# Building of the degree-count one-hots in the second graph layer: engine assignment, its semaphores, and the place of the running maximum in the vector engine's turn

A Trainium2 kernel in raw Bass, reviewed for correctness before it was run.

## The reference

~~~python
import numpy as np
import jax
import jax.numpy as jnp
def _softmax(x, axis=-1):
    return jax.nn.softmax(x, axis=axis)
def _gelu(x):
    return jax.nn.gelu(x, approximate=True)
def _silu(x):
    return jax.nn.silu(x)
def _sigmoid(x):
    return jax.nn.sigmoid(x)
def _layernorm(x, axis=-1, eps=1e-05):
    m = jnp.mean(x, axis=axis, keepdims=True)
    v = jnp.var(x, axis=axis, keepdims=True)
    return (x - m) / jnp.sqrt(v + eps)
def _scatter_add(tgt, idx, src, axis=0):
    return tgt.at[idx].add(src)
def _segment_sum(src, seg, n):
    return jax.ops.segment_sum(src, seg, n)
kernel_name = 'mk_gnn_resnorm_d2_gnn_r32_68e6a0'
def setup_inputs(seed: int=0):
    np.random.seed(seed)
    _w = jnp.asarray
    def _rec_inputs():
        import jax
        import jax.numpy as jnp
        _gk = jax.random.key(seed)
        x = -0.000202 + 1 * jax.random.normal(jax.random.fold_in(_gk, 1), (3125, 128), jnp.float32)
        src = jax.random.randint(jax.random.fold_in(_gk, 2), (100000,), 0, 3125, jnp.int32)
        dst = jnp.minimum((3125 * jax.random.uniform(jax.random.fold_in(_gk, 3), (100000,)) ** 2.0).astype(jnp.int32), 99999)
        _o = jnp.argsort(dst, stable=True)
        src = src[_o]
        dst = dst[_o]
        edge_type_8 = jax.random.randint(jax.random.fold_in(_gk, 12), (100000,), 0, 8, jnp.int32)
        return (x, src, dst, edge_type_8)
    x, src, dst, edge_type_8 = _rec_inputs()
    def _L0_gnn_setup():
        import jax, jax.numpy as jnp
        import numpy as np
        N_NODES = 50000
        N_EDGES = 15625
        F_DIM = 128
        N_REL = 8
        N_LAYERS = 2
        NEG_SLOPE = 0.2
        def _segment_softmax(logits, seg, num_segments):
            m = jax.ops.segment_max(logits, seg, num_segments=num_segments)
            m = jax.lax.stop_gradient(m)
            e = jnp.exp(logits - m[seg])
            denom = jax.ops.segment_sum(e, seg, num_segments=num_segments)
            return e / (denom[seg] + 1e-16)
        def _rgat_layer(h, src, dst, edge_type, W, q, k, b):
            n = h.shape[0]
            xw = jnp.einsum('nf,rfg->rng', h, W)
            out_j = xw[edge_type, src]
            out_i = xw[edge_type, dst]
            logits = jax.nn.leaky_relu((out_i @ q + out_j @ k)[:, 0], NEG_SLOPE)
            alpha = _segment_softmax(logits, dst, n)
            agg = jax.ops.segment_sum(alpha[:, None] * out_j, dst, num_segments=n)
            return agg + b
        key = jax.random.key(seed)
        ks = jax.random.split(key, 6)
        x = jax.random.normal(ks[0], (N_NODES, F_DIM), dtype=jnp.float32)
        edge_index = jax.random.randint(ks[1], (2, N_EDGES), 0, N_NODES)
        edge_type = jax.random.randint(ks[2], (N_EDGES,), 0, N_REL)
        W = jax.random.normal(ks[3], (N_LAYERS, N_REL, F_DIM, F_DIM), dtype=jnp.float32) * (1.0 / np.sqrt(F_DIM)).astype(np.float32)
        att_q = jax.random.normal(ks[4], (N_LAYERS, F_DIM, 1), dtype=jnp.float32) * 0.1
        att_k = jax.random.normal(ks[5], (N_LAYERS, F_DIM, 1), dtype=jnp.float32) * 0.1
        bias = jnp.zeros((N_LAYERS, F_DIM), dtype=jnp.float32)
        return {'x': x, 'W': W, 'att_q': att_q, 'att_k': att_k, 'bias': bias, 'edge_index': edge_index, 'edge_type': edge_type}
    _L0_gnn_all = _L0_gnn_setup()
    _L0_gnn_in = {k: v for k, v in _L0_gnn_all.items() if k in ('W', 'att_q', 'att_k', 'bias')}
    del _L0_gnn_all
    def _L1_gnn_setup():
        import jax, jax.numpy as jnp
        import numpy as np
        N_NODES = 50000
        N_EDGES = 25000
        EPS = 1e-05
        def _gcn_norm(edge_index, num_nodes):
            loop = jnp.arange(num_nodes, dtype=edge_index.dtype)
            src = jnp.concatenate([edge_index[0], loop])
            dst = jnp.concatenate([edge_index[1], loop])
            deg = jax.ops.segment_sum(jnp.ones_like(dst, dtype=jnp.float32), dst, num_segments=num_nodes)
            dinv = jnp.where(deg > 0, jax.lax.rsqrt(deg), 0.0)
            norm = dinv[src] * dinv[dst]
            return (src, dst, norm)
        def _gcn_conv(x, W, b, src, dst, norm, num_nodes):
            h = x @ W
            msg = h[src] * norm[:, None]
            out = jax.ops.segment_sum(msg, dst, num_segments=num_nodes)
            return out + b
        def _batch_norm(x, gamma, beta):
            mean = jnp.mean(x, axis=0)
            var = jnp.mean((x - mean) ** 2, axis=0)
            return (x - mean) * jax.lax.rsqrt(var + EPS) * gamma + beta
        key = jax.random.key(seed)
        ks = jax.random.split(key, 16)
        s = 0.05
        return {'x': jax.random.uniform(ks[0], (N_NODES, 128), dtype=jnp.float32), 'edge_index': jax.random.randint(ks[1], (2, N_EDGES), 0, N_NODES, dtype=jnp.int32), 'W1': jax.random.normal(ks[2], (128, 256), dtype=jnp.float32) * s, 'b1': jnp.zeros((256,), jnp.float32), 'g1': jnp.ones((256,), jnp.float32), 'beta1': jnp.zeros((256,), jnp.float32), 'W2': jax.random.normal(ks[3], (256, 128), dtype=jnp.float32) * s, 'b2': jnp.zeros((128,), jnp.float32), 'g2': jnp.ones((128,), jnp.float32), 'beta2': jnp.zeros((128,), jnp.float32), 'W3': jax.random.normal(ks[4], (128, 128), dtype=jnp.float32) * s, 'b3': jnp.zeros((128,), jnp.float32), 'g3': jnp.ones((128,), jnp.float32), 'beta3': jnp.zeros((128,), jnp.float32)}
    _L1_gnn_all = _L1_gnn_setup()
    _L1_gnn_in = {k: v for k, v in _L1_gnn_all.items() if k in ('W1', 'b1', 'g1', 'beta1', 'W2', 'b2', 'g2', 'beta2', 'W3', 'b3', 'g3', 'beta3')}
    del _L1_gnn_all
    return {'x': x, 'src': src, 'dst': dst, 'edge_type_8': edge_type_8, 'L0_gnn_W': _L0_gnn_in['W'], 'L0_gnn_att_q': _L0_gnn_in['att_q'], 'L0_gnn_att_k': _L0_gnn_in['att_k'], 'L0_gnn_bias': _L0_gnn_in['bias'], 'L1_gnn_W1': _L1_gnn_in['W1'], 'L1_gnn_b1': _L1_gnn_in['b1'], 'L1_gnn_g1': _L1_gnn_in['g1'], 'L1_gnn_beta1': _L1_gnn_in['beta1'], 'L1_gnn_W2': _L1_gnn_in['W2'], 'L1_gnn_b2': _L1_gnn_in['b2'], 'L1_gnn_g2': _L1_gnn_in['g2'], 'L1_gnn_beta2': _L1_gnn_in['beta2'], 'L1_gnn_W3': _L1_gnn_in['W3'], 'L1_gnn_b3': _L1_gnn_in['b3'], 'L1_gnn_g3': _L1_gnn_in['g3'], 'L1_gnn_beta3': _L1_gnn_in['beta3']}
def reference(x, src, dst, edge_type_8, L0_gnn_W, L0_gnn_att_q, L0_gnn_att_k, L0_gnn_bias, L1_gnn_W1, L1_gnn_b1, L1_gnn_g1, L1_gnn_beta1, L1_gnn_W2, L1_gnn_b2, L1_gnn_g2, L1_gnn_beta2, L1_gnn_W3, L1_gnn_b3, L1_gnn_g3, L1_gnn_beta3):
    import jax
    import jax.numpy as jnp
    def _L0_gnn_ref(x, W, att_q, att_k, bias, edge_index, edge_type):
        import jax, jax.numpy as jnp
        import numpy as np
        N_NODES = 50000
        N_EDGES = 15625
        F_DIM = 128
        N_REL = 8
        N_LAYERS = 2
        NEG_SLOPE = 0.2
        def _segment_softmax(logits, seg, num_segments):
            m = jax.ops.segment_max(logits, seg, num_segments=num_segments)
            m = jax.lax.stop_gradient(m)
            e = jnp.exp(logits - m[seg])
            denom = jax.ops.segment_sum(e, seg, num_segments=num_segments)
            return e / (denom[seg] + 1e-16)
        def _rgat_layer(h, src, dst, edge_type, W, q, k, b):
            n = h.shape[0]
            xw = jnp.einsum('nf,rfg->rng', h, W)
            out_j = xw[edge_type, src]
            out_i = xw[edge_type, dst]
            logits = jax.nn.leaky_relu((out_i @ q + out_j @ k)[:, 0], NEG_SLOPE)
            alpha = _segment_softmax(logits, dst, n)
            agg = jax.ops.segment_sum(alpha[:, None] * out_j, dst, num_segments=n)
            return agg + b
        src, dst = (edge_index[0], edge_index[1])
        h = x
        for l in range(W.shape[0]):
            h = _rgat_layer(h, src, dst, edge_type, W[l], att_q[l], att_k[l], bias[l])
            h = jax.nn.relu(h)
        return h
    def _L1_gnn_ref(x, edge_index, W1, b1, g1, beta1, W2, b2, g2, beta2, W3, b3, g3, beta3):
        import jax, jax.numpy as jnp
        import numpy as np
        N_NODES = 50000
        N_EDGES = 25000
        EPS = 1e-05
        def _gcn_norm(edge_index, num_nodes):
            loop = jnp.arange(num_nodes, dtype=edge_index.dtype)
            src = jnp.concatenate([edge_index[0], loop])
            dst = jnp.concatenate([edge_index[1], loop])
            deg = jax.ops.segment_sum(jnp.ones_like(dst, dtype=jnp.float32), dst, num_segments=num_nodes)
            dinv = jnp.where(deg > 0, jax.lax.rsqrt(deg), 0.0)
            norm = dinv[src] * dinv[dst]
            return (src, dst, norm)
        def _gcn_conv(x, W, b, src, dst, norm, num_nodes):
            h = x @ W
            msg = h[src] * norm[:, None]
            out = jax.ops.segment_sum(msg, dst, num_segments=num_nodes)
            return out + b
        def _batch_norm(x, gamma, beta):
            mean = jnp.mean(x, axis=0)
            var = jnp.mean((x - mean) ** 2, axis=0)
            return (x - mean) * jax.lax.rsqrt(var + EPS) * gamma + beta
        n = x.shape[0]
        src, dst, norm = _gcn_norm(edge_index, n)
        h = _gcn_conv(x, W1, b1, src, dst, norm, n)
        h = _batch_norm(jax.nn.relu(h), g1, beta1)
        h = _gcn_conv(h, W2, b2, src, dst, norm, n)
        h = _batch_norm(jax.nn.relu(h), g2, beta2)
        h = _gcn_conv(h, W3, b3, src, dst, norm, n)
        return _batch_norm(h, g3, beta3)
    edge_index = jnp.stack([src, dst])
    x = _layernorm(x + _L0_gnn_ref(x, L0_gnn_W, L0_gnn_att_q, L0_gnn_att_k, L0_gnn_bias, edge_index, edge_type_8), axis=-1)
    x = _layernorm(x + _L1_gnn_ref(x, edge_index, L1_gnn_W1, L1_gnn_b1, L1_gnn_g1, L1_gnn_beta1, L1_gnn_W2, L1_gnn_b2, L1_gnn_g2, L1_gnn_beta2, L1_gnn_W3, L1_gnn_b3, L1_gnn_g3, L1_gnn_beta3), axis=-1)
    return x
_drawn_inputs = setup_inputs
def setup_inputs(seed=0):
    import zlib
    import numpy as np
    out = dict(_drawn_inputs(seed))
    spreads = {'L0_gnn_bias': (0.0, 0.1),
     'L1_gnn_b1': (0.0, 0.1),
     'L1_gnn_g1': (1.0, 0.2),
     'L1_gnn_beta1': (0.0, 0.1),
     'L1_gnn_b2': (0.0, 0.1),
     'L1_gnn_g2': (1.0, 0.2),
     'L1_gnn_beta2': (0.0, 0.1),
     'L1_gnn_b3': (0.0, 0.1),
     'L1_gnn_g3': (1.0, 0.2),
     'L1_gnn_beta3': (0.0, 0.1)}
    factors = {}
    for name, (base, spread) in spreads.items():
        noise = np.random.default_rng([zlib.crc32(name.encode()), seed]).standard_normal(out[name].shape)
        drawn = base * np.exp(spread * noise) if base else spread * noise
        out[name] = jnp.asarray(drawn.astype(out[name].dtype))
    for name, factor in factors.items():
        out[name] = (out[name] * factor).astype(out[name].dtype)
    return out
~~~

## The kernel before

This version passed the check below.

Parts that the change does not touch are left out, as marked.

~~~python
from collections import namedtuple
from contextlib import ExitStack
import concourse.bass as bass
from concourse import mybir
F32 = mybir.dt.float32
BF16 = mybir.dt.bfloat16
I32 = mybir.dt.int32
ALU = mybir.AluOpType
ACT = mybir.ActivationFunctionType
AX_X = mybir.AxisListType.X
P = 128
EDGE_SPLIT = 125
GROUP = 256
TURN = 8
GATHER_PARTS = 4
WINDOW = 8
TILES_PER_GROUP = 3
COUNT_RING = 8
DIGIT_BITS = 4
DIGITS = 2 ** DIGIT_BITS
MASK_UNIT = 2.0 ** 100
NO_MAX = 1e25
FEW = -1e20
ROWS_RELATION = 24
ROWS = 29
LayerSignals = namedtuple("LayerSignals", "wt wts wqk wqks tr hts mm eva evb aip ait aits staged ais xd fd ld no nd pd cd "
                          "td ptd ud ad kd dd oh oha dist cm rn")
ConvSignals = namedtuple("ConvSignals", "y ud ev tr trs mm act bn mm2 y2")
def at_least(engine, semaphore, value):
    if isinstance(value, int) and value <= 0:
        return
    engine.wait_ge(semaphore, value)
def gnn_kernel(nc, x, src, dst, edge_type, W, att_q, att_k, bias,
               W1, b1, g1, beta1, W2, b2, g2, beta2, W3, b3, g3, beta3, out):
    N, F = x.shape
    E = src.shape[0]
    L, R = W.shape[0], W.shape[1]
    NB = -(-N // P)
    FULL, REST = N // P, N % P
    NP = NB * P
    NG_NEEDED = (E + NB * (GROUP - 1)) // GROUP
    TURNS = -(-NG_NEEDED // TURN)
    NG = TURNS * TURN
    GC = -(-NG // P)
    SLOTS = GC * P
    EP = E + GROUP
    EC = E // EDGE_SPLIT
    ROW = F + 2
    WPB = P // WINDOW
    WINS = NB * WPB
    TILES = TILES_PER_GROUP * NG
    TC = -(-TILES // P)
    KEYS = WINDOW * NB
    SHIFT = 7
    assert E // P + WINS <= TILES and KEYS <= 256
    NCH = [(o, min(512, NP - o)) for o in range(0, NP, 512)]
    EPS_LN = 1e-5
    EPS_BN = 1e-5
    PASSES = -(-(N - 1).bit_length() // DIGIT_BITS)
    assert F == P and E % EDGE_SPLIT == 0 and L == 2 and R == 8 and NG <= SLOTS
    def dram(name, shape, dt):
        return nc.dram_tensor(name, shape, dt, kind="Internal").ap()
# ... lines 63 to 71 left out
    with ExitStack() as ctx:
        def sb(name, shape, dt=F32):
            return ctx.enter_context(nc.sbuf_tensor(name, shape, dt))
        def sem(name):
            return ctx.enter_context(nc.semaphore(name))
        bank = [ctx.enter_context(nc.psum_tensor(f"bank{i}", [P, 512], F32)) for i in range(8)]
        ident = sb("ident", [P, P])
        ident_b = sb("ident_b", [P, P], BF16)
        ones = sb("ones", [P, P])
        iota_row = sb("iota_row", [P, P])
        mask_w = sb("mask_w", [P, P], BF16)
# ... lines 83 to 88 left out
        COUNTS_IN = 3 * WPB * KEYS
# ... lines 90 to 93 left out
        acc = acc_flat.rearrange("p (b c) -> p b c", c=ROW)
        keep, key_col, low_col = (shared[:, ACC + n * TCP:ACC + (n + 1) * TCP] for n in range(3))
        rows_out = shared[:, ACC + 3 * TCP:ACC + 3 * TCP + OUT2].rearrange("p (i r c) -> p i r c", i=2, c=ROW)
        win = acc_flat[:, 0:7 * WINS].rearrange("p (n w) -> p n w", w=WINS)
# ... lines 98 to 132 left out
        srcG, dstG, typG = (work[:, :, :].rearrange("p b f -> p (b f)")[:, n * GC * GROUP:(n + 1) * GC * GROUP].bitcast(
            I32).rearrange("p (c e) -> p c e", c=GC) for n in range(3))
        row_col = sb("row_col", [P, SLOTS, 2], I32)
        blk_row = sb("blk_row", [1, SLOTS + 16], I32)
        fresh = sb("fresh", [P, SLOTS])
        blk_bc = sb("blk_bc", [P, SLOTS + 1])
        deg = sb("deg", [P, NB + 1])
        iota_keys = sb("iota_keys", [P, max(WINS, KEYS)])
        iota_b = sb("iota_b", [P, KEYS], BF16)
        in_window = sb("in_window", [P, WPB])
        tile_id = sb("tile_id", [P, TC])
        win_i = sb("win_i", [P, WINS], I32)
        tile_num = sb("tile_num", [P, 6, TC])
        tile_off = sb("tile_off", [P, TC], I32)
        tile_dest = sb("tile_dest", [P, TC], I32)
        dest_row = sb("dest_row", [1, TC * P], I32)
        oh_low = sb("oh_low", [P, 2 * TILES_PER_GROUP, P], BF16)
        oh_key = sb("oh_key", [P, 2 * TILES_PER_GROUP, KEYS], BF16)
        distance = sb("distance", [P, P], BF16)
        running = sb("running", [P, COUNT_RING, KEYS])
        dinv = sb("dinv", [P, NB])
        Wsb = sb("Wsb", [P, L, R, F])
        WT = sb("WT", [P, 2, F])
        qk = sb("qk", [P, L, 2])
        Wqk = sb("Wqk", [P, 2, R])
        bias_bc = sb("bias_bc", [P, L, F])
        W1sb = sb("W1sb", [P, 2 * F])
        W2sb = sb("W2sb", [P, 2, F])
        W3sb = sb("W3sb", [P, F])
        bn_par = sb("bn_par", [P, 3, 4])
        H1_flat = H1[:, :, :].rearrange("p v n -> p (v n)")
        def tile_array(n, dt=F32):
            a = H1_flat[:, n * TC * P:(n + 1) * TC * P]
            return (a.bitcast(dt) if dt != F32 else a).rearrange("p (c e) -> p c e", e=P)
        srcT, dstT, highT = (tile_array(n, I32) for n in range(3))
        keyT, lowT = (tile_array(n) for n in (3, 4))
        placeT = hT[:, 0:TC * P].rearrange("p (c e) -> p c e", e=P)
# ... lines 170 to 191 left out
        part_id = sb("part_id", [P, 1])
        s_x, s_dst, s_w, s_par, s_lists = sem("s_x"), sem("s_dst"), sem("s_w"), sem("s_par"), sem("s_lists")
        s_zero, s_pad, s_iota = sem("s_zero"), sem("s_pad"), sem("s_iota")
        s_const, s_below, s_start, s_start_sb = sem("s_const"), sem("s_below"), sem("s_start"), sem("s_start_sb")
        s_next, s_ready, s_load, s_number, s_before, s_place, s_moved = (
            sem(n) for n in ("s_next", "s_ready", "s_load", "s_number", "s_before", "s_place", "s_moved"))
        sort_chain, s_record = sem("sort_chain"), sem("s_record")
        scattered = [sem(f"scattered{i}") for i in range(PASSES)]
        s_offs, s_blk, s_blk_st, s_blk_ld = sem("s_offs"), sem("s_blk"), sem("s_blk_st"), sem("s_blk_ld")
        s_groups, s_rows, s_rows_st = sem("s_groups"), sem("s_rows"), sem("s_rows_st")
        s_fG, s_colT, s_col = sem("s_fG"), sem("s_colT"), sem("s_col")
        s_fresh, s_blkf = sem("s_fresh"), sem("s_blkf")
        dve_chain = sem("dve_chain")
        act_chain = sem("act_chain")
        act_turn, pool_turn, dve_turn = sem("act_turn"), sem("pool_turn"), sem("dve_turn")
        s_out = sem("s_out")
        s_win_deg, s_win_n, s_tiles, s_keep, s_keep_bc = (sem(n) for n in ("s_win_deg", "s_win_n", "s_tiles", "s_keep", "s_keep_bc"))
        s_dest_st, s_dest_ld, s_tile_edges, s_keys, s_keyT = (
            sem(n) for n in ("s_dest_st", "s_dest_ld", "s_tile_edges", "s_keys", "s_keyT"))
        counted = [sem(f"counted{i}") for i in range(COUNT_RING)]
        counts_in = [sem(f"counts_in{i}") for i in range(3)]
        sq_req, sq_done = sem("sq_req"), sem("sq_done")
        s_h = sem("s_h")
        LS = [LayerSignals(*(None if name in unused else sem(f"L{l}_{name}") for name in LayerSignals._fields)) for l, unused in ((0, ("oh", "oha", "dist", "cm", "rn")), (1, ("kd", "dd")))]
        rows_stored = [[sem(f"L{l}_rows_stored{i}") for i in range(2)] for l in range(L)]
        gathered = [sem(f"gathered{k}") for k in range(TURN)]
        er_loaded = [sem(f"er_loaded{h}") for h in range(2)]
        CS = ConvSignals(*(sem(f"conv_{name}") for name in ConvSignals._fields))
        QN = len(NCH)
        def conv_before(c):
            return c * NB, c * QN, (c + 1) * QN if c else 0
        block = ctx.enter_context(nc.Block())
        @block.sync
        def _(sp):
            sp.dma_start(dst_sp[:, :], dst.rearrange("(p c) -> p c", p=EDGE_SPLIT)).then_inc(s_dst, 16)
            for whole, given in ((src_list, src), (dst_list, dst), (type_list, edge_type)):
                sp.dma_start(whole[0:E, :].rearrange("(p c) o -> p (c o)", p=EDGE_SPLIT),
                             given.rearrange("(p c) -> p c", p=EDGE_SPLIT)).then_inc(s_lists, 16)
            sp.wait_ge(s_pad, 2)
            for whole, o in ((src_list, 0), (dst_list, GROUP), (type_list, 0)):
                sp.dma_start(whole[E:EP, :].rearrange("c o -> o c"), pad_i[:, o:o + GROUP]).then_inc(s_lists, 16)
            sp.wait_ge(s_lists, 16 * 6)
# ... lines 234 to 237 left out
            for l in range(L):
                sp.dma_start(Wsb[:, l, :, :], W[l].rearrange("r f g -> f r g")).then_inc(s_w, 16)
                sp.dma_start(qk[:, l, 0:1], att_q[l]).then_inc(s_w, 16)
                sp.dma_start(qk[:, l, 1:2], att_k[l]).then_inc(s_w, 16)
                sp.dma_start(bias_bc[:, l, :], bias[l].partition_broadcast(P)).then_inc(s_w, 16)
            def sort():
                lists = (src_list, dst_list, type_list)
# ... lines 245 to 254 left out
            with sp.If(sp.value_load(unsorted[0:1, 0:1], min_val=0, max_val=1) == 1):
                sort()
            sp.sem_inc(s_ready, 1)
            sp.dma_start(W1sb[:, :], W1).then_inc(s_par, 16)
            sp.dma_start(W2sb[:, :, :], W2.rearrange("(c p) n -> p c n", p=P)).then_inc(s_par, 16)
# ... lines 260 to 270 left out
            for l in range(L):
# ... lines 272 to 288 left out
                for h in range(2):
                    if l:
                        sp.wait_ge(LS[l - 1].xd, NG)
                    else:
                        sp.wait_ge(s_zero, 2)
                    load_rows(0, h)
                HALF = TILES_PER_GROUP * TURN // 2
                def store_counts(i, h):
# ... lines 297 to 300 left out
                    for j in range(HALF):
                        tile = (2 * i + h) * HALF + j
                        k = (h * HALF + j) % COUNT_RING
                        sp.wait_ge(s.rn, tile + 1)
                        sp.dma_start(counts[bass.ds(dests[j], 1), :, :].rearrange("w p k -> (w p) k"),
                                     running[:, k, :]).then_inc(counted[k], 16)
# ... lines 307 to 326 left out
            def load_counts(c, b, k):
                if not isinstance(b, int) or b >= 3:
                    sp.wait_ge(CS.ud, c * NB + b - 2)
                elif c:
                    sp.wait_ge(CS.ud, c * NB)
                sp.dma_start(count_in[:, k, :, :], counts[bass.ds(b * WPB, WPB), :, :].rearrange("w p k -> p w k")
                             ).then_inc(counts_in[k], 16)
# ... lines 334 to 346 left out
        def _(pool):
# ... lines 348 to 363 left out
            def move_record(n, j):
                if not isinstance(j, int) or j:
                    pool.wait_ge(scattered[n], 16 * j)
                    pool.sem_inc(pool_turn, 1)
                pool.tensor_copy(place_now[:, :], place_i[:, bass.ds(j, 1)]).then_inc(s_record, 1)
                pool.tensor_copy(record_now[:, :], records[:, bass.ds(j, 1), :].rearrange("p o n -> p (o n)")).then_inc(s_record, 1)
                pool.wait_ge(s_record, 2 * (n * EC + j + 1))
                pool.sem_inc(pool_turn, 1)
# ... lines 372 to 384 left out
            for c in range(GC):
                for whole, there in ((src_list, srcG), (dst_list, dstG), (type_list, typG)):
                    pool.indirect_dma_start(there[:, c, :], None, whole,
                                            bass.IndirectOffsetOnAxis(ap=offs_i[:, c:c + 1], axis=0)).then_inc(s_groups, 16)
            def gathers(i, first, done, staged, index, source, width):
                each = TURN // GATHER_PARTS
                for h in range(GATHER_PARTS):
                    if not first:
                        pool.wait_ge(done, (i - 1) * TURN + (h + 1) * each)
                        pool.sem_inc(pool_turn, 1)
                    pool.tensor_copy(stage[:, h, :], index[:, bass.ds((i * TURN + h * each) * 2, 2 * each)]).then_inc(staged, 1)
                    pool.wait_ge(staged, i * GATHER_PARTS + h + 1)
                    pool.sem_inc(pool_turn, 1)
# ... lines 398 to 409 left out
            for l in range(L):
                for i in range(2):
                    pool.wait_ge(rows_stored[l][i], 16 * ((NB + 1 - i) // 2))
                if l:
                    pool.wait_ge(LS[l - 1].ud, NG)
                all_gathers(LS[l].ud, LS[l].staged, rows_flat, table, ROW)
                if l == 0:
# ... lines 417 to 423 left out
        def _(dve):
# ... lines 425 to 626 left out
            def keys_of_tiles():
# ... lines 628 to 642 left out
                link(dve.tensor_copy(lowT, highT))
                dve.engine_nop().then_inc(s_keys, 1)
                dve.wait_ge(s_keyT, 1)
                for n in range(-(-TC // 4)):
                    w = min(4, TC - 4 * n) * P
                    link(dve.tensor_copy(key_col[:, 512 * n:512 * n + w], bank[1 + n][:, 0:w]))
                    link(dve.tensor_copy(low_col[:, 512 * n:512 * n + w], bank[4 + n][:, 0:w]))
                dve.engine_nop().then_inc(s_keys, 1)
            for l in range(L):
                s = LS[l]
# ... lines 653 to 685 left out
                if l:
                    keys_of_tiles()
                else:
                    edges_of_groups()
                link(dve.memset(acc_flat, 0.0))
                link(dve.memset(neg_max[:, :], NO_MAX))
                def accumulate(g, k, b):
                    dve.wait_ge(s.ud, g + 1)
                    dve.wait_ge(s.cd, g + 1)
                    at_least(dve, s.ad, g)
                    dve.scalar_tensor_tensor(acc[:, bass.ds(b, 1), :].rearrange("p o c -> p (o c)"),
                                             acc[:, bass.ds(b, 1), :].rearrange("p o c -> p (o c)"),
                                             shrink[:, k % 4:k % 4 + 1],
                                             bank[4 + k % 2][:, 0:ROW], ALU.mult, ALU.add).then_inc(s.ad, 1)
                def maximum(g, k):
                    m, prev = k % 4, (k + 3) % 4
                    dve.wait_ge(s.fd, g + 1)
                    at_least(dve, s.pd, g - 1)
                    if l == 0:
                        at_least(dve, s.kd, g - 1)
                    dve.sem_inc(dve_turn, 1)
                    dve.tensor_tensor_reduce(logit[:, k % 2, :], bank[k % 2][:, 0:GROUP], lift[:, k % 2, :], 1.0, -3e38,
                                             ALU.add, ALU.max, here[:, m:m + 1]).then_inc(s.ld, 1)
                    at_least(dve, s.nd, g)
                    dve.tensor_tensor(neg_old[:, m:m + 1], neg_max[:, prev:prev + 1], fresh[:, bass.ds(g, 1)],
                                      ALU.max).then_inc(s.no, 1)
                def new_maximum(g, k):
                    m = k % 4
                    at_least(dve, s.cd, g - 3)
                    dve.wait_ge(s.ld, g + 1)
                    dve.wait_ge(s.no, g + 1)
                    dve.scalar_tensor_tensor(neg_max[:, m:m + 1], here[:, m:m + 1], -1.0, neg_old[:, m:m + 1],
                                             ALU.mult, ALU.min).then_inc(s.nd, 1)
                def count_group(g, k):
                    dve.wait_ge(s.ld, g + 1)
                    at_least(dve, s.dd, g - 1)
                    dve.tensor_scalar(cjunk[:, k % 2, :], logit[:, k % 2, :], FEW, 0.0, ALU.is_gt, ALU.add,
                                      accum_out=cnt[:, k % 2:k % 2 + 1]).then_inc(s.kd, 1)
                def add_degrees(g, k, b):
                    dve.wait_ge(s.kd, g + 1)
                    at_least(dve, s.dd, g)
                    dve.tensor_tensor(deg[:, bass.ds(b, 1)], deg[:, bass.ds(b, 1)], cnt[:, k % 2:k % 2 + 1],
                                      ALU.add).then_inc(s.dd, 1)
                def tile_one_hots(g, k, j):
                    t, place = g * TILES_PER_GROUP + j, (k * TILES_PER_GROUP + j) % (2 * TILES_PER_GROUP)
                    if j < TILES_PER_GROUP - 1:
                        dve.tensor_scalar(oh_low[:, place, :], iota_b[:, 0:P], low_col[:, bass.ds(t, 1)], None,
                                          ALU.is_equal).then_inc(s.oh, 1)
                    dve.tensor_scalar(oh_key[:, place, :], iota_b[:, :], key_col[:, bass.ds(t, 1)], None,
                                      ALU.is_equal).then_inc(s.oh, 1)
                def run_counts(g, k, i, j):
                    t, kt = g * TILES_PER_GROUP + j, k * TILES_PER_GROUP + j
                    if j == 0:
                        dve.wait_ge(s.cm, (g + 1) * TILES_PER_GROUP)
                    at_least(dve, counted[kt % COUNT_RING],
                             16 * (i * (TURN * TILES_PER_GROUP // COUNT_RING) + kt // COUNT_RING))
                    at_least(dve, s.rn, t)
                    dve.scalar_tensor_tensor(running[:, kt % COUNT_RING, :], running[:, (kt - 1) % COUNT_RING, :],
                                             keep[:, bass.ds(t, 1)],
                                             bank[6 + j // 2][:, (j % 2) * KEYS:(j % 2 + 1) * KEYS],
                                             ALU.mult, ALU.add).then_inc(s.rn, 1)
                def turn(i):
                    first = isinstance(i, int)
                    b = [None, None, *blocks(0, TURN)] if first else blocks(i * TURN - 2, TURN + 2)
                    for k in range(TURN):
                        g = i * TURN + k
                        if not first or k >= 2:
                            accumulate(g - 2, (k - 2) % TURN, b[k])
                        if l:
                            for j in range(TILES_PER_GROUP):
                                if j == TILES_PER_GROUP - 1:
                                    maximum(g, k)
                                if not first or k >= 2:
                                    run_counts(g - 2, (k - 2) % TURN, i if k >= 2 else i - 1, j)
                                if j == TILES_PER_GROUP - 1:
                                    new_maximum(g, k)
                                tile_one_hots(g, k, j)
                        else:
                            maximum(g, k)
                            count_group(g, k)
                            new_maximum(g, k)
                            add_degrees(g, k, b[k + 2])
                turn(0)
                with dve.Fori(1, TURNS) as i:
                    turn(i)
                b = blocks(NG - 2, 2)
                accumulate(NG - 2, TURN - 2, b[0])
                if l:
                    for g, k in ((NG - 2, TURN - 2), (NG - 1, TURN - 1)):
                        for j in range(TILES_PER_GROUP):
                            run_counts(g, k, TURNS - 1, j)
                accumulate(NG - 1, TURN - 1, b[1])
                dve.wait_ge(s.ad, NG)
                link(dve.tensor_scalar(stat[:, 0, :], acc[:, 0:NB, F], 1e-16, None, ALU.add))
                link(dve.reciprocal(stat[:, 1, :], stat[:, 0, :]))
                link(dve.tensor_tensor(hN[:, :, :], acc[:, 0:NB, 0:F], per_block(stat[:, 1, :]), ALU.mult))
                link(dve.tensor_tensor(hN[:, :, :], hN[:, :, :], bias_bc[:, l, :].unsqueeze(1).to_broadcast([P, NB, F]), ALU.add))
                link(dve.tensor_scalar(hN[:, :, :], hN[:, :, :], 0.0, None, ALU.max))
            dve.wait_ge(LS[0].dd, NG)
            link(dve.tensor_tensor(hN[:, :, :], hN[:, :, :], xN[:, :, :], ALU.add))
            layer_norm(hN, xN, 0)
# ... lines 787 to 791 left out
            for c in range(3):
                s = CS
                _, chunks, acts = conv_before(c)
                dve.engine_nop().then_inc(s.y, 1)
                halves = 2 if c == 0 else 1
                if c == 0:
                    for q, (o, n) in enumerate(NCH):
# ... lines 799 to 809 left out
                link(dve.reciprocal(bst[:, 2, 0:halves], bst[:, 1, 0:halves]))
                col = 0 if c == 0 else c + 1
                link(dve.tensor_tensor(bst[:, 2, 0:halves], bst[:, 2, 0:halves], bn_par[:, 1, col:col + halves], ALU.mult))
                for v in range(halves):
# ... lines 814 to 816 left out
                for q, (o, n) in enumerate(NCH):
# ... lines 818 to 820 left out
                    if c < 2:
                        dve.tensor_tensor(work[:, b0:b0 + nb, :], got,
                                          dinv[:, b0:b0 + nb].unsqueeze(2).to_broadcast([P, nb, F]), ALU.mult).then_inc(s.y2, 1)
                    else:
                        dve.tensor_tensor(hN[:, b0:b0 + nb, :], got, xN[:, b0:b0 + nb, :], ALU.add).then_inc(s.y2, 1)
                dve.wait_ge(s.y2, chunks + QN)
# ... lines 827 to 829 left out
        def _(act):
            def blocks(first, count):
                return nc.values_load_multi_w_load_instructions(
                    blk_row[0:1, bass.ds(first, count)], engines=(mybir.EngineType.Activation,), min_val=0, max_val=NB,
                    skip_runtime_bounds_check_because="a group's block is 0 to NB by its construction")[1]
            act.wait_ge(s_const, 1)
            act.wait_ge(s_blk_ld, 16)
            for l in range(L):
                s = LS[l]
                for b in range(NB):
                    act.wait_ge(s.mm, b + 1)
# ... lines 841 to 844 left out
                if l:
                    act.wait_ge(LS[l - 1].ais, NG + 1)
                act.wait_ge(s.ait, 1)
                for j in range(-(-NB // 8)):
                    nb = min(8, NB - 8 * j)
                    act.activation(aiT[0:ROWS_RELATION, 8 * j:8 * j + nb, :],
                                   bank[j][0:ROWS_RELATION, :].bitcast(BF16)[:, 0:nb * P].rearrange("p (b f) -> p b f", f=P),
                                   ACT.Copy).then_inc(s.aits, 1)
                act.wait_ge(s.aits, -(-NB // 8))
                def stage_ai(g, k, b):
                    at_least(act, s.xd, g - 1)
                    act.sem_inc(act_turn, 1)
                    act.activation(aiS[:, k % 2, :], aiT[:, bass.ds(b, 1), :].rearrange("p o d -> p (o d)"),
                                   ACT.Copy).then_inc(s.ais, 1)
                def exps(g, k):
                    m = k % 4
                    act.wait_ge(s.nd, g + 1)
                    at_least(act, s.td, g - 1)
                    act.activation(prob[:, k % 2, :], logit[:, k % 2, :], ACT.Exp, bias=neg_max[:, m:m + 1]).then_inc(s.pd, 1)
                    at_least(act, s.ad, g - 3)
                    act.activation(shrink[:, m:m + 1], neg_old[:, m:m + 1], ACT.Exp, bias=neg_max[:, m:m + 1],
                                   scale=-1.0).then_inc(s.cd, 1)
                def lifts(g, k):
                    act.wait_ge(s.xd, g + 1)
                    at_least(act, s.ld, g - 1)
                    act.activation(lift[:, k % 2, :], bank[k % 2][:, 0:GROUP], ACT.Relu, scale=-0.8).then_inc(s.fd, 1)
                def move_probs(g, k):
                    act.wait_ge(s.td, g + 1)
                    at_least(act, s.ud, g - 1)
                    act.activation(probT[:, k % 2, :], bank[2 + k % 2][:, 0:GROUP], ACT.Copy).then_inc(s.ptd, 1)
                def last_one_hot(g, k):
                    t, place = g * TILES_PER_GROUP + TILES_PER_GROUP - 1, (k % 2) * TILES_PER_GROUP + TILES_PER_GROUP - 1
                    at_least(act, s.oha, g)
                    act.sem_inc(act_turn, 1)
                    act.activation(distance[:, :], iota_b[:, 0:P], ACT.Abs, bias=low_col[:, bass.ds(t, 1)],
                                   scale=-1.0).then_inc(s.dist, 1)
                    at_least(act, s.cm, (g - 1) * TILES_PER_GROUP)
                    act.wait_ge(s.dist, g + 1)
                    act.activation(oh_low[:, place, :], distance[:, :], ACT.Relu, bias=ones[:, 0:1],
                                   scale=-1.0).then_inc(s.oha, 1)
                def turn(i):
                    first = isinstance(i, int)
                    b = blocks(i * TURN + 1, TURN)
                    for k in range(TURN):
                        g = i * TURN + k
                        if not first or k >= 1:
                            exps(g - 1, (k - 1) % TURN)
                        lifts(g, k)
                        stage_ai(g + 1, (k + 1) % TURN, b[k])
                        if not first or k >= 1:
                            move_probs(g - 1, (k - 1) % TURN)
                        if l:
                            last_one_hot(g, k)
                if l:
                    act.wait_ge(s_keys, 2)
                stage_ai(0, 0, blocks(0, 2)[0])
                turn(0)
                with act.Fori(1, TURNS) as i:
                    turn(i)
                exps(NG - 1, TURN - 1)
                move_probs(NG - 1, TURN - 1)
            def square_root(n, what):
                act.wait_ge(sq_req, n + 1)
                act.activation(what, what, ACT.Sqrt).then_inc(sq_done, 1)
            square_root(0, stat[:, 1, :])
            square_root(1, dinv[:, :])
            act.wait_ge(s_par, 16 * 15)
            for c in range(3):
                s = CS
                done, chunks, acts = conv_before(c)
                col = 0 if c == 0 else c + 1
                func = ACT.Relu if c < 2 else ACT.Identity
                def scale_sums(b, k):
                    act.wait_ge(s.ud, done + b + 1)
                    act.sem_inc(act_turn, 1)
                    act.activation(hN[:, bass.ds(b, 1), :].rearrange("p o f -> p (o f)"), bank[k][:, 0:F], ACT.Copy,
                                   scale=dinv[:, bass.ds(b, 1)]).then_inc(s.ev, 1)
                with act.Fori(0, NB // 3) as i:
                    for k in range(3):
# ... lines 924 to 926 left out
                if c == 0:
                    for n, (v, (o, w)) in enumerate((v, ch) for v in range(2) for ch in NCH):
                        act.wait_ge(s.mm, n + 1)
                        act.activation(H1[:, v, o:o + w], bank[2 + n % 4][:, 0:w], func,
                                       bias=bn_par[:, 0, v:v + 1]).then_inc(s.act, 1)
                else:
                    for q, (o, w) in enumerate(NCH):
                        act.wait_ge(s.tr, chunks + q + 1)
                        act.activation(H1[:, 0, o:o + w], bank[q % 2][:, 0:w], func,
                                       bias=bn_par[:, 0, col:col + 1]).then_inc(s.act, 1)
                square_root(2 + c, bst[:, 1, 0:2 if c == 0 else 1])
            square_root(5, stat[:, 1, :])
        @block.tensor
        def _(pe):
            pe.wait_ge(s_below, 1)
            pe.matmul(bank[0][:, 0:NB + 2], ones[0:EDGE_SPLIT, :], below[:, :], start=True, stop=True).then_inc(s_start, 1)
            pe.wait_ge(s_blk, 1)
            with pe.If(pe.value_load(unsorted[0:1, 0:1], min_val=0, max_val=1) == 1):
                for n in range(PASSES):
                    pe.wait_ge(s_number, n + 1)
                    pe.matmul(bank[0][:, 0:DIGITS], earlier, number[:, 0, :], start=True, stop=True)
                    pe.matmul(bank[0][:, DIGITS:2 * DIGITS], ones[:, :], number[:, 0, :], start=True, stop=True).then_inc(s_before, 1)
            pe.wait_ge(s_const, 1)
            for l in range(L):
                s = LS[l]
                h = xN if l == 0 else hN
                loads = 32 * TURNS * l
                row_loads = 16 * TURNS * l
                if l:
                    pe.wait_ge(s_win_deg, 1)
                    pe.matmul(bank[0][:, 0:WINS], ones[:, :], win[:, 6, :], start=True, stop=True).then_inc(s_win_n, 1)
                pe.wait_ge(s_h, l + 1)
                for r in range(R):
# ... lines 960 to 990 left out
                if l:
                    pe.wait_ge(s_keep, 1)
                    for n in range(TC):
                        ins = pe.matmul(bank[1 + n // 4][:, (n % 4) * P:(n % 4 + 1) * P], ones[:, :], keyT[:, n, :],
                                        start=True, stop=True)
                    ins.then_inc(s_keep_bc, 1)
                    pe.wait_ge(s_keys, 1)
                    for n in range(TC):
                        pe.transpose(bank[1 + n // 4][:, (n % 4) * P:(n % 4 + 1) * P], keyT[:, n, :], ident[:, :])
                        ins = pe.transpose(bank[4 + n // 4][:, (n % 4) * P:(n % 4 + 1) * P], lowT[:, n, :], ident[:, :])
                    ins.then_inc(s_keyT, 1)
                    pe.wait_ge(s_keys, 2)
                else:
                    pe.wait_ge(s_fG, 1)
                    for h in range(2):
# ... lines 1006 to 1008 left out
                    pe.wait_ge(s_blkf, 1)
                    pe.matmul(bank[0][:, 0:SLOTS], ones[0:1, :], fresh[0:1, :], start=True, stop=True).then_inc(s_fresh, 1)
                    pe.wait_ge(s_blkf, 2)
                def logits(g, k, i):
                    hb = k // (TURN // 2)
                    pe.wait_ge(s.ais, g + 1)
                    at_least(pe, s.ld, g - 1)
                    pe.wait_ge(er_loaded[hb], row_loads + 16 * (i + 1))
                    there = bank[k % 2]
# ... lines 1018 to 1024 left out
                    ins.then_inc(s.xd, 1)
                def turn_probs(g, k):
                    pe.wait_ge(s.pd, g + 1)
                    at_least(pe, s.ptd, g - 1)
                    for t in range(2):
                        ins = pe.transpose(bank[2 + k % 2][:, t * P:(t + 1) * P], prob[:, k % 2, t * P:(t + 1) * P], ident[:, :])
                    ins.then_inc(s.td, 1)
                def sums(g, k):
                    pe.wait_ge(s.ptd, g + 1)
                    at_least(pe, s.ad, g - 1)
                    for t in range(2):
                        ins = pe.matmul(bank[4 + k % 2][:, 0:ROW], probT[:, k % 2, t * P:(t + 1) * P], msg[:, k, t, :],
                                        start=(t == 0), stop=(t == 1))
                    ins.then_inc(s.ud, 1)
                def count_edges(g, k):
                    at_least(pe, s.rn, g * TILES_PER_GROUP)
                    for j in range(TILES_PER_GROUP):
                        place = (k * TILES_PER_GROUP + j) % (2 * TILES_PER_GROUP)
                        pe.wait_ge(s.oh, g * (2 * TILES_PER_GROUP - 1) + min(2 * (j + 1), 2 * TILES_PER_GROUP - 1))
                        if j == TILES_PER_GROUP - 1:
                            pe.wait_ge(s.oha, g + 1)
                        pe.matmul(bank[6 + j // 2][:, (j % 2) * KEYS:(j % 2 + 1) * KEYS], oh_low[:, place, :],
                                  oh_key[:, place, :], start=True, stop=True).then_inc(s.cm, 1)
                def turn(i):
                    first = isinstance(i, int)
                    for k in range(TURN):
                        g = i * TURN + k
                        logits(g, k, i)
                        if not first or k >= 2:
                            sums(g - 2, (k - 2) % TURN)
                        if l and (not first or k >= 2):
                            count_edges(g - 2, (k - 2) % TURN)
                        if not first or k >= 1:
                            turn_probs(g - 1, (k - 1) % TURN)
                turn(0)
                with pe.Fori(1, TURNS) as i:
                    turn(i)
                sums(NG - 2, TURN - 2)
                turn_probs(NG - 1, TURN - 1)
# ... lines 1064 to 1068 left out
            for c in range(3):
# ... lines 1070 to 1073 left out
                def block_sums(b, k, turn):
                    at_least(pe, s.ev, done + b - 2)
                    pe.wait_ge(counts_in[k], 16 * (c * (NB // 3 + (k < NB % 3)) + turn + 1))
                    for j in range(NB):
                        pe.matmul(bank[k][:, 0:F], by_source_block[:, k, :, j], work[:, j, :],
                                  start=(j == 0), stop=False)
                    pe.matmul(bank[k][:, 0:F], ident[:, :], work[:, bass.ds(b, 1), :].rearrange("p o f -> p (o f)"),
                              start=False, stop=True).then_inc(s.ud, 1)
                for k in range(3):
                    block_sums(k, k, 0)
# ... lines 1084 to 1089 left out
                for q, (o, n) in enumerate(NCH):
                    if q >= 2:
                        pe.wait_ge(s.trs if c == 0 else s.act, acts + q - 1)
                    for j in range(n // P):
                        ins = pe.transpose(bank[q % 2][:, j * P:(j + 1) * P], hN[:, o // P + j, :], ident[:, :])
# ... lines 1095 to 1117 left out
_INS = ["x", "src", "dst", "edge_type_8", "L0_gnn_W", "L0_gnn_att_q", "L0_gnn_att_k", "L0_gnn_bias",
        "L1_gnn_W1", "L1_gnn_b1", "L1_gnn_g1", "L1_gnn_beta1", "L1_gnn_W2", "L1_gnn_b2", "L1_gnn_g2", "L1_gnn_beta2",
        "L1_gnn_W3", "L1_gnn_b3", "L1_gnn_g3", "L1_gnn_beta3"]
def kernel(**inputs):
# ... lines 1122 to 1127 left out
    for name in _INS:
        a = _np.ascontiguousarray(inputs[name])
        arrays[f"in_{name}_dram"] = a
        args.append(nc.dram_tensor(f"in_{name}_dram", a.shape, _mybir.dt.from_np(a.dtype), kind="ExternalInput").ap())
    out = nc.dram_tensor("out_0_dram", inputs["x"].shape, _mybir.dt.float32, kind="ExternalOutput").ap()
# ... lines 1133 to 1136 left out
~~~

## The change

In layer 1 each group also counts edges for three tiles, by multiplying a one-hot of the low digit with a one-hot of the key. The change builds all three low one-hots on the vector engine with one `is_equal` each, instead of building the third on the scalar engine as `relu(1 - |low - iota|)`. That drops the `distance` buffer, the `oha` and `dist` semaphores and the scalar engine's wait on `s_keys`. The maximum and new maximum move from tile 2 to tile 1 of the turn, so that the scalar engine gets `neg_max` earlier.

~~~diff
--- before.py
+++ after.py
@@ -23,9 +23,9 @@
 FEW = -1e20
 ROWS_RELATION = 24
 ROWS = 29
 LayerSignals = namedtuple("LayerSignals", "wt wts wqk wqks tr hts mm eva evb aip ait aits staged ais xd fd ld no nd pd cd "
-                          "td ptd ud ad kd dd oh oha dist cm rn")
+                          "td ptd ud ad kd dd oh cm rn")
 ConvSignals = namedtuple("ConvSignals", "y ud ev tr trs mm act bn mm2 y2")
 def at_least(engine, semaphore, value):
     if isinstance(value, int) and value <= 0:
         return
@@ -147,9 +147,8 @@
         tile_dest = sb("tile_dest", [P, TC], I32)
         dest_row = sb("dest_row", [1, TC * P], I32)
         oh_low = sb("oh_low", [P, 2 * TILES_PER_GROUP, P], BF16)
         oh_key = sb("oh_key", [P, 2 * TILES_PER_GROUP, KEYS], BF16)
-        distance = sb("distance", [P, P], BF16)
         running = sb("running", [P, COUNT_RING, KEYS])
         dinv = sb("dinv", [P, NB])
         Wsb = sb("Wsb", [P, L, R, F])
         WT = sb("WT", [P, 2, F])
@@ -211,9 +210,9 @@
         counted = [sem(f"counted{i}") for i in range(COUNT_RING)]
         counts_in = [sem(f"counts_in{i}") for i in range(3)]
         sq_req, sq_done = sem("sq_req"), sem("sq_done")
         s_h = sem("s_h")
-        LS = [LayerSignals(*(None if name in unused else sem(f"L{l}_{name}") for name in LayerSignals._fields)) for l, unused in ((0, ("oh", "oha", "dist", "cm", "rn")), (1, ("kd", "dd")))]
+        LS = [LayerSignals(*(None if name in unused else sem(f"L{l}_{name}") for name in LayerSignals._fields)) for l, unused in ((0, ("oh", "cm", "rn")), (1, ("kd", "dd")))]
         rows_stored = [[sem(f"L{l}_rows_stored{i}") for i in range(2)] for l in range(L)]
         gathered = [sem(f"gathered{k}") for k in range(TURN)]
         er_loaded = [sem(f"er_loaded{h}") for h in range(2)]
         CS = ConvSignals(*(sem(f"conv_{name}") for name in ConvSignals._fields))
@@ -727,11 +726,10 @@
                     dve.tensor_tensor(deg[:, bass.ds(b, 1)], deg[:, bass.ds(b, 1)], cnt[:, k % 2:k % 2 + 1],
                                       ALU.add).then_inc(s.dd, 1)
                 def tile_one_hots(g, k, j):
                     t, place = g * TILES_PER_GROUP + j, (k * TILES_PER_GROUP + j) % (2 * TILES_PER_GROUP)
-                    if j < TILES_PER_GROUP - 1:
-                        dve.tensor_scalar(oh_low[:, place, :], iota_b[:, 0:P], low_col[:, bass.ds(t, 1)], None,
-                                          ALU.is_equal).then_inc(s.oh, 1)
+                    dve.tensor_scalar(oh_low[:, place, :], iota_b[:, 0:P], low_col[:, bass.ds(t, 1)], None,
+                                      ALU.is_equal).then_inc(s.oh, 1)
                     dve.tensor_scalar(oh_key[:, place, :], iota_b[:, :], key_col[:, bass.ds(t, 1)], None,
                                       ALU.is_equal).then_inc(s.oh, 1)
                 def run_counts(g, k, i, j):
                     t, kt = g * TILES_PER_GROUP + j, k * TILES_PER_GROUP + j
@@ -752,13 +750,13 @@
                         if not first or k >= 2:
                             accumulate(g - 2, (k - 2) % TURN, b[k])
                         if l:
                             for j in range(TILES_PER_GROUP):
-                                if j == TILES_PER_GROUP - 1:
+                                if j == 1:
                                     maximum(g, k)
                                 if not first or k >= 2:
                                     run_counts(g - 2, (k - 2) % TURN, i if k >= 2 else i - 1, j)
-                                if j == TILES_PER_GROUP - 1:
+                                if j == 1:
                                     new_maximum(g, k)
                                 tile_one_hots(g, k, j)
                         else:
                             maximum(g, k)
@@ -871,18 +869,8 @@
                 def move_probs(g, k):
                     act.wait_ge(s.td, g + 1)
                     at_least(act, s.ud, g - 1)
                     act.activation(probT[:, k % 2, :], bank[2 + k % 2][:, 0:GROUP], ACT.Copy).then_inc(s.ptd, 1)
-                def last_one_hot(g, k):
-                    t, place = g * TILES_PER_GROUP + TILES_PER_GROUP - 1, (k % 2) * TILES_PER_GROUP + TILES_PER_GROUP - 1
-                    at_least(act, s.oha, g)
-                    act.sem_inc(act_turn, 1)
-                    act.activation(distance[:, :], iota_b[:, 0:P], ACT.Abs, bias=low_col[:, bass.ds(t, 1)],
-                                   scale=-1.0).then_inc(s.dist, 1)
-                    at_least(act, s.cm, (g - 1) * TILES_PER_GROUP)
-                    act.wait_ge(s.dist, g + 1)
-                    act.activation(oh_low[:, place, :], distance[:, :], ACT.Relu, bias=ones[:, 0:1],
-                                   scale=-1.0).then_inc(s.oha, 1)
                 def turn(i):
                     first = isinstance(i, int)
                     b = blocks(i * TURN + 1, TURN)
                     for k in range(TURN):
@@ -892,12 +880,8 @@
                         lifts(g, k)
                         stage_ai(g + 1, (k + 1) % TURN, b[k])
                         if not first or k >= 1:
                             move_probs(g - 1, (k - 1) % TURN)
-                        if l:
-                            last_one_hot(g, k)
-                if l:
-                    act.wait_ge(s_keys, 2)
                 stage_ai(0, 0, blocks(0, 2)[0])
                 turn(0)
                 with act.Fori(1, TURNS) as i:
                     turn(i)
@@ -1039,11 +1023,9 @@
                 def count_edges(g, k):
                     at_least(pe, s.rn, g * TILES_PER_GROUP)
                     for j in range(TILES_PER_GROUP):
                         place = (k * TILES_PER_GROUP + j) % (2 * TILES_PER_GROUP)
-                        pe.wait_ge(s.oh, g * (2 * TILES_PER_GROUP - 1) + min(2 * (j + 1), 2 * TILES_PER_GROUP - 1))
-                        if j == TILES_PER_GROUP - 1:
-                            pe.wait_ge(s.oha, g + 1)
+                        pe.wait_ge(s.oh, 2 * (g * TILES_PER_GROUP + j + 1))
                         pe.matmul(bank[6 + j // 2][:, (j % 2) * KEYS:(j % 2 + 1) * KEYS], oh_low[:, place, :],
                                   oh_key[:, place, :], start=True, stop=True).then_inc(s.cm, 1)
                 def turn(i):
                     first = isinstance(i, int)
~~~

## The check

The check is the build for the chip, then a run in the instruction-level simulator with its race detector on. The run must end, and the outputs must be finite and agree with the reference within bounds. The ways it can end:

A. it passes
B. a data race: two accesses to the same memory (SBUF, PSUM or DRAM) that nothing orders, a PSUM bank conflict among them
C. a semaphore race: a wait that different increments can meet, or an increment or clear that is not ordered with a wait and can change what the wait sees
D. deadlock or hang: instructions wait on each other for ever, whether the build finds the cycle, the simulator stops, or the run times out
E. NaN or inf turns up in an output or on the way
F. wrong values: finite, but they differ from the reference by more than the check allows
G. a read of memory that was never written or still holds another tile's data, or an access out of bounds
H. the build refuses the kernel: no space, an operand or instruction that the hardware rules do not allow, or a check of the builder such as low-precision accumulation
I. the chip stops the program with an error

## The review, before the run

Sizes: N=3125 gives NB=25. NG_NEEDED is 106375//256=415, so TURNS=52 and NG=416. TILES is 1248 and TC is 10, so `low_col` has 1280 columns and the last index t=1247 fits.

**`s.oh` counts.** The vector engine now increments it twice per tile, six times per group, always in program order. The tensor engine waits `2 * (g * TILES_PER_GROUP + j + 1)`. For g=0, j=0 that is 2, after `oh_low` and `oh_key` of tile 0. For g=415, j=2 it is 2496, the exact total. Only the vector engine increments `s.oh`, so no other increment can meet the wait.

**`oh_low[:, place]`, third slot, now written by the vector engine.** The place is (k%2)*3+j, so group g overwrites the slot of group g-2. `run_counts(g-2, .., 0)` runs before `tile_one_hots(g, k, 0)` and waits `s.cm >= (g-1)*3`. That covers all three matmuls of g-2, which themselves waited for the older writes. Groups 0 and 1 have no earlier user. Slots 0 and 1 already relied on this chain.

**Banks 6 and 7.** `count_edges(g)` waits `s.rn >= 3g`, and `run_counts(g)` waits `s.cm >= 3(g+1)` before the first read. Engines alternate on these banks as before.

**Moved maximum.** `maximum(g)` reads `bank[k % 2]` after `s.fd >= g+1`, which follows `s.xd`. `logits(g+2)` waits `s.ld >= g+1` before writing that bank again. `logit`, `neg_old` and `neg_max` keep their waits on `pd`, `nd` and `cd`. `accumulate(g-2)`, which waits `cd >= g-1`, still comes first. With `j == 1`, both calls occur exactly once per group, including in the first two groups.

**New deadlock edges.** `run_counts(g-2, 1)` now follows `maximum(g)`. That needs `lifts(g)`, `logits(g)`, their row loads, and `exps(g-1)`, which needs `new_maximum(g-1)` from the previous turn. None of these engine dependencies needs `run_counts(g-2, 1)`; `count_edges(g-2)` needs `rn` only up to `3(g-2)`.

The sync queue is the doubtful link, because part of its loop is not shown. `store_counts` takes 12 tiles at a time, so each of its blocks ends on j=2 of a group. A queue that had to finish such a block before loading rows for the group two later would already have hung, since `maximum(g)` preceded `run_counts(g-2, 2)`. The new edge adds no cycle at that granularity. The ring of eight still asks only for tile t-8 to be stored.

**Removed wait on `s_keys` in the scalar engine.** It guarded `low_col`, which that engine no longer reads. Only `stage_ai(0)`, its block loads and those at the start of `turn(0)` can now run earlier. `stage_ai(0)` reads `aiT`, after the `aits` wait, and writes `aiS` slot 0. Its layer 0 readers are finished, since `lifts(NG-1)` waited `xd >= NG`. Every later scalar step waits on `xd >= 1`, and the tensor engine reaches that only after its own `s_keys >= 2`. An overlap of `aiS` with the key arrays is not visible: H1 holds five 1280-column arrays, filling 6400 columns.

**Other ordering that `oha` and `cm` gave by accident.** `prob`, `probT`, `lift`, `shrink` and `aiS` each have explicit waits on `td`, `ud`, `ld`, `ad` and `xd`. Layer 0 runs the same scalar code without `last_one_hot`, so those waits suffice.

**Names.** The `unused` tuples match the shorter `LayerSignals`. No shown line still uses `oha`, `dist` or `distance`.

**Numerics.** For integer digits and a bf16 iota of 0 to 127, `is_equal` gives the same 0/1 as the old formula, also for a pad value outside the range. The instruction form is the one used for tiles 0 and 1. No operand is new to the builder.

The place that deserves the least trust is the earlier `stage_ai(0)` together with the hidden sync loop.

A 93%, B 2%, C 1%, D 2%, E 0.3%, F 0.7%, G 0.3%, H 0.6%, I 0.1%

Forecast: A

## The result

The version passed the check.

## Which parts matter

Each of these was run through the same check:

- the change without its part at lines 151 to 215 (from `distance = sb("distance", [P, P], BF16)`) of the kernel before: passed the check

## Why

The riskiest place is the third slot of `oh_low`, which passes from the scalar engine to the vector engine. The place is `(k * TILES_PER_GROUP + j) % (2 * TILES_PER_GROUP)`, so group g overwrites the slot of group g-2. The old scalar code waited for that reader itself with `at_least(act, s.cm, (g - 1) * TILES_PER_GROUP)`. The new vector code has no such wait in `tile_one_hots`.

The wait it relies on stands earlier in the same vector trip. `run_counts(g-2, .., 0)` executes `dve.wait_ge(s.cm, (g + 1) * TILES_PER_GROUP)` with its own g, which is 3(g-1) here. That covers all three matmuls of group g-2. Only then does `tile_one_hots(g, k, 0)` follow. Groups 0 and 1 skip `run_counts` but have no earlier reader. Calling `tile_one_hots` ahead of `run_counts` would have let the vector engine overwrite operands still being read (not run).

The second place is the count in `s.oh`. The vector engine now makes two increments per tile, six per group, always low before key. The tensor engine waits for `2 * (g * TILES_PER_GROUP + j + 1)`, which is 8 for g=1, j=0: both one-hots of tile 3 are then done. The old formula would have given 5 + 2 = 7 there, reached when `oh_low` is finished but `oh_key` is not. Keeping it would have left a read unordered with its write at g=0, j=2, where `at_least` skips the wait on `s.rn` and the old formula gives 5 instead of 6 (not run). Over 416 groups the last wait is 2496, equal to the total.

The third place is the moved maximum. `run_counts(g-2, 1)` now stands behind `maximum(g)`, which waits for `s.fd`. That in turn needs the scalar engine's `lifts(g)` and the tensor engine's `logits(g)`. The need for `logits(g)` is not new. In the tensor engine's turn, `logits(g, k, i)` precedes `count_edges(g - 2, ..)`, and `run_counts(g-2, 0)` already waits for that `count_edges`. So the row loads of group g had to arrive before j = 0 was done in either version.

What remains is `lifts(g)`, which follows `exps(g-1)` on the scalar engine. It needs `new_maximum(g-1)`, issued in the vector engine's previous trip. `count_edges(g-2)` waits only for `s.rn` up to 3(g-2) and for one-hots made in trip g-2. None of the waits named here is met by a step placed after it.

The data of the maximum stay ordered. `accumulate(g-2)` still runs first and waits `s.cd` to g-1, so the four-deep slots of `here`, `neg_old` and `neg_max` are free. `logit` keeps `at_least(dve, s.pd, g - 1)`.

Of the operands shown, the removed `act.wait_ge(s_keys, 2)` guarded `low_col`, which that engine no longer reads. The `aiS` writes keep their `s.xd` waits from group 2 on. For groups 0 and 1 `stage_ai` asks for none, but the layer 0 readers had finished, since `lifts(NG - 1)` waited for `s.xd` to reach NG. Where `aiS` lies in memory is not shown; that the earlier first write harms nothing there rests on the pass.

The values agree: for integer digits, `is_equal` gives the 0 or 1 that `relu(1 - |low - iota|)` gave.

The run without the part at lines 151 to 215 kept the `distance` buffer and the longer `unused` tuple, and also passed. With the rest of the change in place, that buffer and the two extra names in that tuple are idle, and freeing the buffer did not decide the result. No run separates the new engine assignment from the moved maximum, and none shown tells whether either saves time. Lines left out, among them most of the sync engine's loop, rest on the pass itself.

## On a chip

The Trainium skill's page "SBUF — State Buffer" says that a vector instruction in a two-port mode locks the port pair it shares with GpSimd, so that DMA descriptors issued from GpSimd wait. The extra `tensor_scalar` per group may therefore delay the row gathers on a chip. Nothing shown measures that, or whether the change is faster.

## The review in hindsight

The review forecast a pass and was right. The step that decided it was finding the order for the reused slot outside the changed function: "`run_counts(g-2, .., 0)` runs before `tile_one_hots(g, k, 0)` and waits `s.cm >= (g-1)*3`." For `s.oh` it gave two increments per tile, their fixed order and the two end points, 2 and 2496; with a wait that is linear in the tile number, these cover every tile.

One argument was weaker than it had to be. It called the sync queue "the doubtful link" and closed it by the granularity of `store_counts`, then left it among the least trusted places. The printed lines close it directly. The tensor engine issues `logits(g, k, i)` before `count_edges(g - 2, ..)`, and `run_counts(g-2, 0)` waits for all three of those matmuls. So from group 2 on the vector engine already needed the row loads of group g to finish j = 0 (groups 0 and 1 have no `run_counts` there), and moving the maximum to j = 1 adds no demand on the sync queue, whatever its hidden lines do.

## What to carry to other kernels

When work moves from one engine to another, list every wait the old engine made for it, and for each that guards a buffer still in use find the line in the new engine's program order that now does the same. Recount a shared semaphore's waits whenever the number of increments per trip changes, at the first tile where the old and new formulas differ (here g = 0, j = 2) and at the last. When a step is moved within a trip, ask what the steps before it on that engine already waited for; such a dependency adds nothing new, and every other wait of the moved step has to be traced to its producer.
